# A change to a kernel

A Trainium2 kernel in raw Bass. Each change is traced through the code before it is run; then its result is given, and at the end why.

## The inputs

From the reference program:

~~~python
kernel_name = 'mk_decoder_postln_d1_seqx_r4_5ae26f'
~~~

The reference program's inputs, by name, type and shape:

~~~text
x: float32 [16, 112, 256]
ctx_768: float32 [16, 375, 192]
L0_attn_Wq: float32 [256, 256]
L0_attn_Wk: float32 [256, 64]
L0_attn_Wv: float32 [256, 64]
L0_attn_Wo: float32 [256, 256]
L0_xattn_Wq: float32 [256, 1024]
L0_xattn_Wk: float32 [192, 1024]
L0_xattn_Wv: float32 [192, 1024]
L0_xattn_Wout: float32 [1024, 256]
L0_xattn_bout: float32 [256]
L0_ffn_W1: float32 [1024, 256]
L0_ffn_b1: float32 [1024]
L0_ffn_W2: float32 [256, 1024]
L0_ffn_b2: float32 [256]
~~~

## The kernel

This version passes the check below. Parts that the changes do not touch are left out, as marked.

~~~python
from contextlib import ExitStack
import concourse.bass as bass
from concourse import mybir
F32 = mybir.dt.float32
F16 = mybir.dt.float16
ALU = mybir.AluOpType
ACT = mybir.ActivationFunctionType
AX = mybir.AxisListType
P = 128
NB, T, D = 16, 112, 256
NT = NB * T
NH_S, NG, DH_S = 16, 4, 16
NJ = NH_S // NG
DPAD = 32
SC, CD = 375, 192
NKEY = NB * SC
NH, DH = 8, 128
INNER = NH * DH
FF = 4 * D
LN_EPS = 1e-5
WSCALE = 32.0
KT = 125
NKT = NKEY // KT
GT = 4
NGRP = NKT // GT
QB = 256
NQB = NT // QB
QT = QB // P
KC = 500
NKC = NKEY // KC
QC = 448
NQC = NT // QC
VW = 2 * DH + 1
KPAD = 16
SIM_SCALE = 1.5 * DH ** -0.5
LIFT = 5.545177444479562 / SIM_SCALE
WA_Q, WA_K, WA_V = 0, NJ * P, NJ * P + P
WA_N = WA_V + NG * DH_S
CH = 1000
def build(nc, xT, x, WA, Wo, ctxT, Wq, Wk, Wv, Wout, bout, W1T, b1, W2T, b2, o_dram, out):
    with ExitStack() as top:
# ... lines 42 to 45 left out
        def credit(eng, s, n):
            eng.sem_inc(s, n)
        psum = top.enter_context(nc.psum_tensor("psum", [P, 8, 512], F32))
# ... lines 49 to 59 left out
        def counted(eng, start, end, step):
            return eng.Fori(start, end - step + 1, step)
        def chain(eng, s):
            n = [0]
            def run(ins):
                n[0] += 1
                ins.then_inc(s, 1)
                eng.wait_ge(s, n[0])
            return run
        def layer_norm(tag, to_dram=False):
            s_agg, s_sq, s_r = sem(tag + "agg"), sem(tag + "sqrt"), sem(tag + "rstd")
            s_n, s_t, s_hi, s_lo, s_cp = [sem(tag + n) for n in ("norm", "tr", "hi", "lo", "copy")]
            s_st = [sem(f"{tag}store{r}") for r in range(2)]
            with nc.Block() as block:
                @block.vector
                def _(v):
# ... lines 76 to 83 left out
                    def low(b, r):
                        v.wait_ge(s_hi, b + r + 1)
                        v.tensor_tensor(yT_lo[:, :, bass.ds((b + r) * T, T)],
                                        psum[:, r, 0:2 * T].rearrange("p (k t) -> p k t", k=2),
                                        yT_hi[:, :, bass.ds((b + r) * T, T)],
                                        ALU.subtract).then_inc(s_lo, 1)
                    def normalise(b):
                        for r in range(2):
# ... lines 92 to 96 left out
                            v.tensor_scalar(norm_buf[r][:, :], res[:, b + r, :], meanvar[:, b + r, 0:1],
                                            rstd[:, bass.ds(b + r, 1)], ALU.subtract, ALU.mult).then_inc(s_n, 1)
# ... lines 99 to 110 left out
                def _(a):
                    a.wait_ge(s_agg, NB + 1)
                    a.activation(rstd[:, :], rstd[:, :], ACT.Sqrt).then_inc(s_sq, 1)
                    if not to_dram:
                        with counted(a, 0, NB, 2) as b:
                            for r in range(2):
                                a.wait_ge(s_t, b + r + 3)
                                a.activation(yT_hi[:, :, bass.ds((b + r) * T, T)],
                                             psum[:, r, 0:2 * T].rearrange("p (k t) -> p k t", k=2),
                                             ACT.Copy).then_inc(s_hi, 1)
# ... lines 121 to 143 left out
                def _(sp):
# ... lines 145 to 148 left out
                    with counted(sp, 0, NB, 2) as b:
                        for r in range(2):
                            sp.wait_ge(s_n, b + r + 1)
                            sp.dma_start(out[bass.ds((b + r) * T, T), :], norm_buf[r][:, :]).then_inc(
# ... lines 153 to 155 left out
        with ExitStack() as ab:
# ... lines 157 to 161 left out
            wkv = {n: [sb(ab, f"w{n}_{part}", [P, INNER], F16) for part in ("hi", "lo", "s_hi", "s_lo")]
                   for n in "kv"}
            with ExitStack() as pa:
# ... lines 165 to 173 left out
                q_hi = sb(pa, "q_hi", [P, NJ, NT], F16)
                q_lo = sb(pa, "q_lo", [P, NJ, NT], F16)
# ... lines 176 to 194 left out
                tasks = [[(lambda st: st[:, :, 0:INNER], Wq.rearrange("(k p) n -> p k n", p=P))],
# ... lines 196 to 199 left out
                with nc.Block() as block:
                    @block.sync
                    def _(sp):
# ... lines 203 to 206 left out
                        for i, task in enumerate(tasks):
                            if i >= 2:
                                sp.wait_ge(s_staged, i - 1)
                            for dst, src in task:
                                sp.dma_start(dst(stage[i % 2]), src).then_inc(s_stage[i % 2], 16)
                    @block.gpsimd
                    def _(g):
# ... lines 214 to 223 left out
                        for i, task in enumerate(tasks):
# ... lines 225 to 234 left out
                            elif i in (1, 2):
                                hi, lo, s_hi, s_lo = wkv["kv"[i - 1]]
# ... lines 237 to 241 left out
                            elif i == 3:
                                hi, lo = [w[:, :, :].rearrange("p h n -> p (h n)") for w in (wout_hi, wout_lo)]
                                run(g.tensor_copy(hi, flat))
                                run(g.tensor_tensor(lo, flat, hi, ALU.subtract))
                            else:
                                c0 = (i - 4) * CH
                                hi, lo, s = [t[:, c0:c0 + CH] for t in (ctx_hi, ctx_lo, ctx_s)]
# ... lines 249 to 255 left out
                    def _(pe):
                        pe.wait_ge(s_split, 4)
                        with pe.Fori(0, NQC) as c:
                            cols = bass.ds(c * QC, QC)
# ... lines 260 to 297 left out
                        def weighted_v(b, r):
# ... lines 299 to 305 left out
                            mm.then_inc(s_av, 1)
# ... lines 307 to 341 left out
                    def _(a):
                        with a.Fori(0, NQC) as c:
                            cols = bass.ds(c * QC, QC)
                            for j in range(NJ):
                                a.wait_ge(s_pj, c * 6 + j + 1)
                                a.activation(q_hi[:, j, cols], psum[:, j, 0:QC], ACT.Copy,
                                             scale=1 / WSCALE).then_inc(s_ph, 1)
                            a.wait_ge(s_pj, c * 6 + NJ + 1)
                            a.wait_ge(s_prep, 2)
                            for g in range(NG):
                                rows32 = slice(g * DPAD, (g + 1) * DPAD)
                                a.activation(kb_hi[rows32, g, cols], psum[rows32, NJ, 0:QC], ACT.Copy,
                                             scale=1 / WSCALE).then_inc(s_ph, 1)
                        def exps(b, r):
                            u = b * 2 + r
                            a.wait_ge(s_sub, u + 3)
                            a.wait_ge(s_T, u + 1)
                            a.activation(prob[r][:, :, :], shifted[r][:, :, :], ACT.Exp,
                                         scale=DH_S ** -0.5).then_inc(s_exp, 1)
                        def copy_probT(b, r):
                            u = b * 2 + r
                            a.wait_ge(s_T, u + 3)
                            a.wait_ge(s_av, u + 1)
                            a.activation(probT[r][:, :, :].rearrange("p (c h) t -> p c (h t)", c=2),
                                         psum[0:T, 4:6, 0:4 * T], ACT.Copy).then_inc(s_ptc, 1)
                        def copy_attT(b):
                            a.wait_ge(s_at, b + 2)
                            a.activation(attT[:, :, :], psum[:, 7, 0:2 * T].rearrange("p (k t) -> p k t", k=2),
                                         ACT.Copy).then_inc(s_atc, 1)
# ... lines 371 to 387 left out
                    def _(v):
# ... lines 389 to 394 left out
                        v.tensor_scalar(wa_hi[:, :, :], wa32[:, :, :], WSCALE, None, ALU.mult).then_inc(s_split, 1)
                        v.wait_ge(s_split, 2)
                        v.tensor_tensor(yT_lo[:, :, :], x32[:, :, :], yT_hi[:, :, :],
                                        ALU.subtract).then_inc(s_split, 1)
                        v.scalar_tensor_tensor(wa_lo[:, :, :], wa32[:, :, :], WSCALE, wa_hi[:, :, :],
                                               ALU.mult, ALU.subtract).then_inc(s_split, 1)
                        credit(v, s_pl, 9)
                        v.wait_ge(s_prep, 3)
                        with v.Fori(0, NQC) as c:
                            cols = bass.ds(c * QC, QC)
                            for j in range(NJ):
                                v.wait_ge(s_ph, c * 8 + j + 1)
                                v.scalar_tensor_tensor(q_lo[:, j, cols], psum[:, j, 0:QC], 1 / WSCALE,
                                                       q_hi[:, j, cols], ALU.mult, ALU.subtract).then_inc(s_pl, 1)
                            for g in range(NG):
                                rows32 = slice(g * DPAD, (g + 1) * DPAD)
                                v.wait_ge(s_ph, c * 8 + NJ + g + 1)
                                v.scalar_tensor_tensor(kb_lo[rows32, g, cols], psum[rows32, NJ, 0:QC], 1 / WSCALE,
                                                       kb_hi[rows32, g, cols], ALU.mult,
                                                       ALU.subtract).then_inc(s_pl, 1)
                            v.wait_ge(s_pj, c * 6 + 6)
                            v.tensor_scalar(vs[:, bass.ds(c * 4, 4), :, 0:DH_S],
                                            psum[0:T, 5, 0:256].rearrange("p (b g d) -> p b g d", b=4, g=NG),
                                            1 / WSCALE, None, ALU.mult).then_inc(s_pl, 1)
                        def shift(b, r):
# ... lines 420 to 426 left out
                            for c in range(2):
                                ins = v.tensor_tensor(
                                    shifted[r][:, 4 * c:4 * c + 4, :],
                                    psum[0:T, 2 * r + c, 0:4 * T].rearrange("p (h t) -> p h t", h=4),
                                    mx[r][:, 4 * c:4 * c + 4].unsqueeze(2).broadcast_to([T, 4, T]), ALU.subtract)
                            ins.then_inc(s_sub, 1)
                        def normalise(b, r):
                            u = b * 2 + r
                            av = psum[0:T, 6, 0:8 * (DH_S + 1)].rearrange("p (h w) -> p h w", h=8)
                            v.wait_ge(s_av, u + 3)
# ... lines 437 to 439 left out
                            heads = att[:, :].rearrange("p (g j d) -> p j g d", g=NG, j=NJ)
                            for jj in range(2):
                                ins = v.tensor_tensor(
                                    heads[:, 2 * r + jj, :, :], av[:, 4 * jj:4 * jj + 4, 0:DH_S],
                                    rden[:, 4 * jj:4 * jj + 4].unsqueeze(2).broadcast_to([T, 4, DH_S]), ALU.mult)
                            ins.then_inc(s_nrm, 1)
# ... lines 446 to 464 left out
                        batch(0, first=True)
                        with v.Fori(1, NB - 1) as b:
                            batch(b)
                        batch(NB - 1, last=True)
                        residual(NB - 1)
            layer_norm("ln1_")
            with ExitStack() as pb:
                k_hi = sb(pb, "k_hi", [P, 2, NKEY + KPAD], F16)
                k_lo = sb(pb, "k_lo", [P, 2, NKEY + KPAD], F16)
                v_all = sb(pb, "v_all", [P, NKT, VW], F16)
                q_hi = sb(pb, "qx_hi", [P, 2, QB], F16)
                q_lo = sb(pb, "qx_lo", [P, 2, QB], F16)
                shifted = [sb(pb, f"sx{r}", [P, GT, QB], F32) for r in range(2)]
                e32 = [sb(pb, f"e32_{r}", [P, GT, QB], F32) for r in range(2)]
                e_hi = [sb(pb, f"e_hi{r}", [P, GT, QB], F16) for r in range(2)]
                e_lo = [sb(pb, f"e_lo{r}", [P, GT, QB], F16) for r in range(2)]
                part_max = sb(pb, "part_max", [P, QT, NKC], F32)
                row_max = sb(pb, "row_max", [P, QT], F32)
                diag = sb(pb, "diag", [P, QB], F32)
                max_b = sb(pb, "max_b", [P, QB], F32)
                o_buf = sb(pb, "o_buf", [P, QT, VW], F32)
                (s_init, s_part, s_qk, s_sub, s_e, s_hi, s_lo, s_av, s_oev, s_od, s_rm, s_dg) = [
                    sem("b_" + n) for n in ("init", "part", "qk", "sub", "e", "hi", "lo", "av", "oev",
                                            "od", "rm", "dg")]
                s_full = [sem(f"b_full{i}") for i in range(2)]
                s_free = [sem(f"b_free{i}") for i in range(2)]
                HG = NQB * NGRP
                LAST_QB = NQB - 1
                START, START_PARTS = (26, 24), 1 + NKC + NGRP
                MID, MID_PARTS = (15, 13), 3
                ENDING, ENDING_PARTS = (20, 18), 1 + NGRP
                MID7 = (14, 12)
                HEAD = [LAST_QB * MID[i] + ENDING[i] for i in range(2)]
                HEAD_PARTS = LAST_QB * MID_PARTS + ENDING_PARTS
                class Turns:
                    def __init__(self, banks=(0, 0), parts=0):
                        self.banks, self.parts = list(banks), parts
                        self.more, self.more_parts = [0, 0], 0
                    def bank(self, i):
                        self.more[i] += 1
                        return self.banks[i] + self.more[i]
# ... lines 506 to 511 stand in the diff
                def block_turns(h, qb, kind):
                    mid, parts = (MID, MID_PARTS) if kind in ("k", "v") else (MID7, 1)
# ... lines 514 to 547 stand in the diff
                            block_steps(h, qb, "k")
                        block_steps(h, LAST_QB, "v")
                    with eng.Fori(0, LAST_QB) as qb:
                        block_steps(NH - 1, qb, "m")
                    block_steps(NH - 1, LAST_QB, "")
                def start_tasks(eng, side):
                    t = Turns()
                    side(t, ("q", 0, 0), 0, 0, 0, 0)
                    with counted(eng, 0, NKC, 2) as c:
                        loop = Turns([1 + c // 2, c // 2], 1 + c)
                        for r in range(2):
                            side(loop, ("k", 1 - r, r), 0, 0, c, 0)
                    with counted(eng, 0, NGRP, 2) as c:
                        loop = Turns([7 + c // 2 * 3, 6 + c // 2 * 3], 1 + NKC + c)
                        for r in range(2):
                            for task in (("m", 0, c + r), ("m", 1, c + r), ("v", r, c + r)):
                                side(loop, task, 0, 0, 0, 0)
                    t = Turns([START[0] - 1, START[1]], START_PARTS)
                    side(t, ("b", 0, 0), 0, 0, 0, 0)
                with nc.Block() as block:
                    @block.tensor
                    def _(pe):
                        def scores(f, step, hp, np_, r):
                            pe.wait_ge(s_sub, f + 1)
                            for i in range(GT):
                                keys = bass.ds((step * GT + i) * KT, P)
                                for n, (k, q) in enumerate(((k_hi, q_hi), (k_hi, q_lo), (k_lo, q_hi))):
                                    mm = pe.matmul(psum[:, 2 * r + i // 2, (i % 2) * QB:(i % 2 + 1) * QB],
                                                   lhsT=k[:, hp, keys], rhs=q[:, np_, :],
                                                   start=(n == 0), stop=(n == 2))
                            mm.then_inc(s_qk, 1)
                        def attend(f, step, r, first=False, last=False):
                            pe.wait_ge(s_lo, f + 3)
                            for i in range(GT):
                                for t in range(QT):
                                    start, stop = first and i == 0, last and i == GT - 1
                                    hi, lo = (e_hi, VW), (e_lo, DH + 1)
                                    for n, (e, w) in enumerate((lo, hi) if stop else (hi, lo)):
                                        mm = pe.matmul(psum[:, 4 + t, 0:w], lhsT=e[r][0:KT, i, t * P:(t + 1) * P],
                                                       rhs=v_all[0:KT, step * GT + i, 0:w],
                                                       start=start and n == 0, stop=stop and n == 1)
                            mm.then_inc(s_av, 1)
                        def side(turns, task, h, n, k0, q0):
                            what, i, index = task
                            pe.wait_ge(s_free[i], turns.bank(i))
                            hd = bass.ds(h * DH, DH)
                            bank = psum[:, 6 + i, :]
                            if what == "q":
                                for x, (k, w, y) in enumerate([(k, w, y) for k in range(2) for w, y in (
                                        (wq_hi, yT_hi), (wq_hi, yT_lo), (wq_lo, yT_hi))]):
                                    mm = pe.matmul(bank[:, 0:QB], lhsT=w[:, k, hd], rhs=y[:, k, bass.ds(q0, QB)],
                                                   start=(x == 0), stop=(x == 5))
                            elif what == "k":
                                whi, wlo, wshi, wslo = wkv["k"]
                                for x, (w, y) in enumerate(((whi, ctx_hi), (whi, ctx_lo), (wlo, ctx_hi),
                                                            (wshi, ctx_s), (wslo, ctx_s))):
                                    mm = pe.matmul(bank[:, 0:KC], lhsT=w[:, hd],
                                                   rhs=y[:, bass.ds((k0 + index) * KC, KC)],
                                                   start=(x == 0), stop=(x == 4))
                            elif what == "v":
                                whi, wlo, wshi, wslo = wkv["v"]
                                for g in range(GT):
                                    keys = bass.ds((index * GT + g) * KT, P)
                                    for x, (y, w) in enumerate(((ctx_hi, whi), (ctx_hi, wlo), (ctx_lo, whi),
                                                                (ctx_s, wshi), (ctx_s, wslo))):
                                        mm = pe.matmul(bank[:, g * DH:(g + 1) * DH], lhsT=y[:, keys],
                                                       rhs=w[:, hd], start=(x == 0), stop=(x == 4))
                            elif what == "m":
                                mm = pe.matmul(bank[:, 0:KC], lhsT=q_hi[:, n & 1, i * P:(i + 1) * P],
                                               rhs=k_hi[:, h & 1, bass.ds(index * KC, KC)], start=True, stop=True)
                            else:
                                pe.wait_ge(s_dg, n + 1)
                                mm = pe.matmul(bank[:, 0:QB], lhsT=ones[:, :], rhs=diag[:, :],
                                               start=True, stop=True)
                            mm.then_inc(s_full[i], 1)
                        def block_steps(h, qb, kind):
                            n = h * NQB + qb
                            f0 = n * NGRP
                            turns = block_turns(h, qb, kind)
                            h1, q1 = (h + 1, 0) if kind == "v" else (h, qb * QB + QB)
                            def sides(tasks):
                                for task in tasks:
                                    side(turns, task, h + 1 if task[0] == "k" else h1, n + 1, qb * 2, q1)
                            def step(s, r, before, between, after):
                                sides(before)
                                if isinstance(s, int) and s >= NGRP - 2:
                                    if kind:
                                        scores(f0 + s + 2, s + 2 - NGRP, h1 & 1, (n + 1) & 1, r)
                                else:
                                    scores(f0 + s + 2, s + 2, h & 1, n & 1, r)
                                sides(between)
                                first = isinstance(s, int) and s == 0
                                if first:
                                    pe.wait_ge(s_oev, n + 1)
                                attend(f0 + s, s, r, first, isinstance(s, int) and s == NGRP - 1)
                                sides(after)
                            walk(pe, turns, kind, step)
                        credit(pe, s_av, 2)
                        pe.wait_ge(s_init, 4)
                        start_tasks(pe, side)
                        for i in range(2):
                            pe.wait_ge(s_free[i], START[i] + (1 if i else 0))
                        scores(0, 0, 0, 0, 0)
                        scores(1, 1, 0, 0, 1)
                        heads(pe, block_steps)
                    @block.scalar
                    def _(a):
                        def exps(f, r):
                            a.wait_ge(s_sub, f + 3)
                            a.wait_ge(s_lo, f + 1)
                            a.activation(e32[r][0:KT, :, :], shifted[r][0:KT, :, :], ACT.Exp,
                                         scale=SIM_SCALE).then_inc(s_e, 1)
# ... lines 660 to 704 stand in the diff
                            v.wait_ge(s_qk, f + 1)
                            v.wait_ge(s_hi, f + 1)
                            for c in range(2):
                                ins = v.tensor_tensor(
                                    shifted[r][0:KT, 2 * c:2 * c + 2, :],
# ... lines 710 to 733 stand in the diff
                                ins = v.tensor_reduce(part_max[:, i, one], bank[:, 0:KC], AX.X, ALU.max)
                            else:
                                v.wait_ge(s_free[0], number)
                                v.wait_ge(s_free[1], turns.banks[1] + turns.more[1] + 1)
                                v.tensor_reduce(row_max[:, :], part_max[:, :, :], AX.X, ALU.max).then_inc(s_rm, 1)
                                v.wait_ge(s_rm, n + 1)
                                v.tensor_tensor(diag[:, :].rearrange("p (t q) -> p t q", t=QT),
                                                ident[:, :].unsqueeze(1).broadcast_to([P, QT, P]),
                                                row_max[:, :].unsqueeze(2).broadcast_to([P, QT, P]),
                                                ALU.mult).then_inc(s_dg, 1)
                                v.wait_ge(s_full[i], number)
                                ins = v.tensor_scalar(max_b[:, :], bank[:, 0:QB], -LIFT, None, ALU.add)
                            ins.then_inc(s_free[i], 1)
                            if what == "b":
                                v.wait_ge(s_free[i], number + 1)
                        def block_steps(h, qb, kind):
                            n = h * NQB + qb
                            f0 = n * NGRP
                            turns = block_turns(h, qb, kind)
                            h1 = h + 1 if kind == "v" else h
                            def sides(tasks):
                                for task in tasks:
                                    side(turns, task, h + 1 if task[0] == "k" else h1, n + 1, qb * 2, 0)
                            def step(s, r, before, between, after):
                                sides(before)
                                spread = [t for t in between if t[0] == "b"]
                                sides(spread)
                                if kind or not (isinstance(s, int) and s >= NGRP - 2):
                                    shift(f0 + s + 2, r)
                                sides([t for t in between if t[0] != "b"])
                                sides(after)
                            walk(v, turns, kind, step)
                        credit(v, s_sub, 2)
                        for i in range(2):
                            credit(v, s_free[i], 1)
                        for t in (k_hi, k_lo):
                            v.memset(t[:, :, NKEY:NKEY + KPAD], 0.0).then_inc(s_init, 1)
                        v.memset(v_all[:, :, DH:DH + 1], 1.0).then_inc(s_init, 1)
                        v.memset(part_max[:, :, :], 0.0).then_inc(s_init, 1)
                        v.wait_ge(s_init, 4)
                        start_tasks(v, side)
                        shift(0, 0)
                        shift(1, 1)
                        heads(v, block_steps)
                    @block.gpsimd
                    def _(g):
                        credit(g, s_lo, 2)
                        with counted(g, 0, NH * HG, 2) as f:
                            for r in range(2):
                                g.wait_ge(s_hi, f + (r + 3))
                                g.tensor_tensor(e_lo[r][0:KT, :, :], e32[r][0:KT, :, :], e_hi[r][0:KT, :, :],
                                                ALU.subtract).then_inc(s_lo, 1)
                    @block.sync
                    def _(sp):
                        credit(sp, s_od, 16)
                        with sp.Fori(0, NH) as h:
                            with sp.Fori(0, NQB) as qb:
                                sp.wait_ge(s_oev, h * NQB + qb + 2)
                                sp.dma_start(o_dram[bass.ds(qb * QB, QB), bass.ds(h * VW, VW)].rearrange(
                                    "(t p) w -> p t w", p=P), o_buf[:, :, :]).then_inc(s_od, 16)
                        sp.wait_ge(s_od, NH * NQB * 16 + 16)
        with ExitStack() as cd:
# ... lines 796 to 800 left out
            with ExitStack() as pc:
                w32 = [sb(pc, f"w32_{i}", [P, 2 * FF], F32) for i in range(2)]
                below = [sb(pc, f"below{i}", [P, 2 * FF], F32) for i in range(2)]
                scale, above_of, below_of = [sb(pc, n, [P, 2], F32) for n in ("scale", "above_of", "below_of")]
                sum_p = sb(pc, "sum_p", [P, 2], F32)
                raw = [sb(pc, f"raw{r}", [T, NH, VW], F32) for r in range(2)]
                o_sum = [sb(pc, f"o_sum{r}", [T, NH, DH], F32) for r in range(2)]
                rden = [sb(pc, f"rden_c{r}", [T, NH], F32) for r in range(2)]
                oT_hi = [sb(pc, f"oT_hi{r}", [P, NH, T], F16) for r in range(2)]
                oT_lo = [sb(pc, f"oT_lo{r}", [P, NH, T], F16) for r in range(2)]
                s_w, s_bias, s_b1, s_b2 = sem("c_w"), sem("c_bias"), sem("c_b1"), sem("c_b2")
                s_raw = [sem(f"c_raw{r}") for r in range(2)]
                (s_below, s_ab, s_tot, s_t, s_seed, s_rd, s_sum, s_on, s_tr, s_hi, s_lo, s_wp, s_add, s_bn) = [
                    sem("c_" + n) for n in ("below", "ab", "tot", "t", "seed", "rd", "sum", "on", "tr", "hi", "lo",
                                            "wp", "add", "bn")]
                with nc.Block() as block:
                    @block.sync
                    def _(sp):
                        def load_raw(b):
                            for r in range(2):
                                sp.wait_ge(s_on, b + (r + 1))
                                sp.dma_start(raw[r][:, :, :].rearrange("p h w -> p (h w)"),
                                             o_dram[bass.ds((b + r) * T, T), :]).then_inc(s_raw[r], 16)
# ... lines 824 to 831 left out
                        with counted(sp, 2, NB, 2) as b:
# ... lines 833 to 836 left out
                    def _(g):
                        def add_parts(b):
                            for r in range(2):
                                g.wait_ge(s_raw[r], b * 8 + 16)
                                g.wait_ge(s_tr, b + (r + 1))
                                g.tensor_tensor(o_sum[r][:, :, :], raw[r][:, :, 0:DH], raw[r][:, :, DH + 1:VW],
# ... lines 843 to 845 left out
                        with g.Fori(0, NB) as b:
                            g.tensor_tensor(res[:, b, :], res[:, b, :], bout_b[:, :], ALU.add).then_inc(s_seed, 1)
                        with counted(g, 2, NB, 2) as b:
# ... lines 849 to 854 left out
                    def _(v):
# ... lines 856 to 860 left out
                        def thresholds():
                            v.wait_ge(s_tot, 1)
                            v.tensor_scalar(scale[:, :], psum[:, 7, 0:2], 1.0 / (D * FF), 1e-8,
                                            ALU.mult, ALU.max).then_inc(s_t, 1)
                            v.wait_ge(s_t, 1)
                            v.tensor_scalar(above_of[:, :], scale[:, :], 0.5, None, ALU.mult).then_inc(s_t, 1)
                            v.tensor_scalar(below_of[:, :], scale[:, :], -0.5, None, ALU.mult).then_inc(s_t, 1)
                        def ternary():
                            for i in range(2):
                                v.wait_ge(s_below, i + 1)
                                wt = (w1t, w2t)[i][:, :, :].rearrange("p k n -> p (k n)")
                                v.scalar_tensor_tensor(wt, w32[i][:, :], above_of[:, i:i + 1], below[i][:, :],
                                                       ALU.is_gt, ALU.subtract).then_inc(s_ab, 1)
                        def normalise(b, r):
                            v.wait_ge(s_raw[r], b * 8 + 16)
                            v.reciprocal(rden[r][:, :], raw[r][:, :, DH]).then_inc(s_rd, 1)
                            v.wait_ge(s_rd, b + (r + 1))
                            v.wait_ge(s_sum, b + (r + 1))
                            v.tensor_tensor(o_sum[r][:, :, :], o_sum[r][:, :, :],
                                            rden[r][:, :].unsqueeze(2).broadcast_to([T, NH, DH]),
                                            ALU.mult).then_inc(s_on, 1)
                        def low(b, r):
                            v.wait_ge(s_hi, b + (r + 1))
                            v.tensor_tensor(oT_lo[r][:, :, :].rearrange("p (c h) t -> p c (h t)", c=2),
                                            psum[:, 2 * r:2 * r + 2, 0:4 * T],
                                            oT_hi[r][:, :, :].rearrange("p (c h) t -> p c (h t)", c=2),
                                            ALU.subtract).then_inc(s_lo, 1)
                        def residual(b, r):
                            v.wait_ge(s_wp, b + (r + 3))
                            v.scalar_tensor_tensor(res[:, b + r, :], psum[0:T, 4 + r, 0:D], 1 / WSCALE,
                                                   res[:, b + r, :], ALU.mult, ALU.add).then_inc(s_add, 1)
# ... lines 892 to 914 left out
                    def _(a):
                        with counted(a, 0, NB, 2) as b:
                            for r in range(2):
                                a.wait_ge(s_tr, b + (r + 3))
                                a.wait_ge(s_wp, b + (r + 1))
                                a.activation(oT_hi[r][:, :, :].rearrange("p (c h) t -> p c (h t)", c=2),
                                             psum[:, 2 * r:2 * r + 2, 0:4 * T], ACT.Copy).then_inc(s_hi, 1)
# ... lines 922 to 951 left out
            with ExitStack() as pd:
# ... lines 953 to 958 left out
                with nc.Block() as block:
                    @block.tensor
                    def _(pe):
                        credit(pe, s_f2, NI)
                        with pe.Fori(0, NQC) as c:
                            cols = bass.ds(c * QC, QC)
# ... lines 965 to 987 left out
                    def _(v):
# ... lines 989 to 991 left out
                        with v.Fori(0, NQC) as c:
                            v.wait_ge(s_f2, c * NI + NI)
                            for f in range(NF):
# ... lines 995 to 997 left out
                                v.tensor_tensor(hT_lo[:, f, :], h32[f % 2][:, :], hT_hi[:, f, :],
                                                ALU.subtract).then_inc(s_hl, 1)
# ... lines 1000 to 1038 left out
~~~

## The check

Each version is built for the chip and then run in the instruction-level simulator with its race detector on. The run must end, and the outputs must be finite and agree with the reference within bounds. A version can fail by a data race, a semaphore race, a deadlock, NaN or inf, wrong values, a read of memory that it has not written, or a refusal by the build. The simulator fills memory that was never written with NaN and refuses most reads of bytes that still belong to an earlier tile.

## Change 1, to the kernel above

~~~diff
--- before.py
+++ after.py
@@ -506,6 +506,10 @@
                     def part(self):
                         self.more_parts += 1
                         return self.parts + self.more_parts
+                    def save(self):
+                        return self.banks, self.parts, list(self.more), self.more_parts
+                    def restore(self, saved):
+                        self.banks, self.parts, self.more, self.more_parts = saved
                     def skip(self, banks, parts):
                         self.banks = [self.banks[i] + banks[i] for i in range(2)]
                         self.parts = self.parts + parts
@@ -514,34 +518,40 @@
                     return Turns([START[i] + h * HEAD[i] + qb * mid[i] for i in range(2)],
                                  START_PARTS + h * HEAD_PARTS + qb * parts)
                 def walk(eng, turns, kind, step):
-                    if not kind:
-                        early = [[], [], [], []]
+                    def m(bank, piece):
+                        return [("m", bank, piece)]
+                    def v(bank, tile_group):
+                        return [("v", bank, tile_group)] if kind == "v" else []
+                    q, spread = [("q", 0, 0)], [("b", 0, 0)]
+                    if kind == "v":
+                        early = [(q, [], v(1, 0)), (m(0, 0), m(1, 0), v(0, 1)),
+                                 (m(1, 1), m(0, 1), v(1, 2)), (m(0, 2), m(1, 2), v(0, 3))]
                     else:
-                        early = [[("k", 1, 0)] if kind == "k" else [],
-                                 ([("k", 0, 1)] if kind == "k" else []) + [("m", 0, 0), ("m", 1, 0)],
-                                 [("m", 0, 1), ("m", 1, 1)], [("m", 0, 2), ("m", 1, 2)]]
+                        k = [[("k", i, 1 - i)] if kind == "k" else [] for i in range(2)]
+                        early = [(q, k[1], []), (k[0], m(1, 0), m(0, 0)),
+                                 (m(1, 1), m(0, 1), []), (m(1, 2), m(0, 2), [])]
                     for s in range(4):
-                        tasks = early[s] + ([("v", s % 2, s)] if kind == "v" else [])
-                        only_v = tasks[:1] == [("v", s % 2, s)]
-                        step(s, s % 2, [("q", 0, 0)] if s == 0 and kind else [],
-                             [] if only_v else tasks[:1], tasks if only_v else tasks[1:])
-                    pairs = 3
-                    with eng.Fori(0, pairs) as j:
-                        done = (turns.banks, turns.parts, list(turns.more), turns.more_parts)
-                        per = [0, 0] if not kind else [4, 4] if kind == "v" else [3, 3]
-                        per_parts = 2 if kind == "v" else 0
-                        turns.skip([j * per[0], j * per[1]], j * per_parts)
-                        for r in range(2):
-                            s, p = j * 2 + (4 + r), j * 3 + 3
-                            tasks = [("m", 0, p), ("m", 1, p), ("m", 0, p + 1)] if r == 0 else \
-                                [("m", 1, p + 1), ("m", 0, p + 2), ("m", 1, p + 2)]
-                            v = [("v", r, s)] if kind == "v" else []
-                            step(s, r, [], tasks[:1] if kind else [], (tasks[1:] if kind else []) + v)
-                        turns.banks, turns.parts, turns.more, turns.more_parts = done
-                        turns.skip([pairs * n for n in per], pairs * per_parts)
-                    for s in (10, 11):
-                        step(s, s % 2, [], [("b", 0, 0)] if s == 10 and kind else [],
-                             [("v", s % 2, s)] if kind == "v" else [])
+                        step(s, s % 2, *(early[s] if kind else ([], [], [])))
+                    trips = 3
+                    per = [0, 0] if not kind else [4, 4] if kind == "v" else [3, 3]
+                    per_parts = 2 if kind == "v" else 0
+                    with eng.Fori(0, trips) as j:
+                        saved = turns.save()
+                        turns.skip([j * n for n in per], j * per_parts)
+                        s, p = j * 2 + 4, j * 3 + 3
+                        if kind == "v":
+                            step(s, 0, m(1, p), m(0, p), m(1, p + 1) + v(0, s))
+                            step(s + 1, 1, m(1, p + 2), m(0, p + 1), v(1, s + 1) + m(0, p + 2))
+                        elif kind:
+                            step(s, 0, m(1, p), m(0, p), m(1, p + 1))
+                            step(s + 1, 1, m(0, p + 1), m(1, p + 2), m(0, p + 2))
+                        else:
+                            step(s, 0, [], [], [])
+                            step(s + 1, 1, [], [], [])
+                        turns.restore(saved)
+                    turns.skip([trips * n for n in per], trips * per_parts)
+                    step(10, 0, [], spread if kind else [], v(1, 10))
+                    step(11, 1, [], [], v(0, 11))
                 def heads(eng, block_steps):
                     with eng.Fori(0, NH - 1) as h:
                         with eng.Fori(0, LAST_QB) as qb:
@@ -660,45 +670,20 @@
                             a.wait_ge(s_av, f + 1)
                             a.activation(e_hi[r][0:KT, :, :], shifted[r][0:KT, :, :], ACT.Exp,
                                          scale=SIM_SCALE).then_inc(s_hi, 1)
-                        def side(turns, task, h, n, k0, q0):
-                            what, i, index = task
-                            number = turns.bank(i)
-                            if what not in "qkv":
-                                return
-                            if what == "q":
-                                dst, src = q_hi[:, n & 1, :], psum[:, 6 + i, 0:QB]
-                            elif what == "k":
-                                dst = k_hi[:, h & 1, bass.ds((k0 + index) * KC, KC)]
-                                src = psum[:, 6 + i, 0:KC]
-                            else:
-                                dst = v_all[0:KT, bass.ds(index * GT, GT), 0:DH]
-                                src = psum[0:KT, 6 + i, :].rearrange("p (g d) -> p g d", g=GT)
-                            a.wait_ge(s_full[i], number)
-                            a.activation(dst, src, ACT.Copy, scale=1 / WSCALE).then_inc(s_part, 1)
-                        def block_steps(h, qb, kind):
-                            n = h * NQB + qb
-                            f0 = n * NGRP
-                            turns = block_turns(h, qb, kind)
-                            h1 = h + 1 if kind == "v" else h
-                            def sides(tasks):
-                                for task in tasks:
-                                    side(turns, task, h + 1 if task[0] == "k" else h1, n + 1, qb * 2, 0)
-                            def step(s, r, before, between, after):
-                                sides(before)
-                                if kind or not (isinstance(s, int) and s >= NGRP - 2):
-                                    exps(f0 + s + 2, r)
-                                sides(between)
-                                sides(after)
-                            walk(a, turns, kind, step)
-                            a.wait_ge(s_av, f0 + NGRP + 2)
+                        def block_steps(n, groups):
+                            with counted(a, 2, groups, 2) as s:
+                                for r in range(2):
+                                    exps(n * NGRP + s + r, r)
+                            a.wait_ge(s_av, n * NGRP + NGRP + 2)
                             a.wait_ge(s_od, n * 16 + 16)
                             a.activation(o_buf[:, :, :], psum[:, 4:6, 0:VW], ACT.Copy).then_inc(s_oev, 1)
                         credit(a, s_hi, 2)
                         credit(a, s_oev, 1)
-                        start_tasks(a, side)
                         exps(0, 0)
                         exps(1, 1)
-                        heads(a, block_steps)
+                        with a.Fori(0, NH * NQB - 1) as n:
+                            block_steps(n, NGRP + 2)
+                        block_steps(NH * NQB - 1, NGRP)
                     @block.vector
                     def _(v):
                         def shift(f, r):
@@ -710,24 +695,25 @@
                                     psum[0:KT, 2 * r + c, :].rearrange("p (i q) -> p i q", i=2),
                                     max_b[0:KT, :].unsqueeze(1).broadcast_to([KT, 2, QB]), ALU.subtract)
                             ins.then_inc(s_sub, 1)
-                        def low(dst, src, hi):
-                            return v.scalar_tensor_tensor(dst, src, 1 / WSCALE, hi, ALU.mult, ALU.subtract)
+                        def split(turns, dst_hi, dst_lo, src):
+                            v.tensor_scalar(dst_hi, src, 1 / WSCALE, None, ALU.mult).then_inc(s_part, 1)
+                            v.wait_ge(s_part, turns.part())
+                            return v.scalar_tensor_tensor(dst_lo, src, 1 / WSCALE, dst_hi, ALU.mult, ALU.subtract)
                         def side(turns, task, h, n, k0, q0):
                             what, i, index = task
                             number = turns.bank(i)
                             bank = psum[:, 6 + i, :]
                             if what in "qkv":
-                                v.wait_ge(s_part, turns.part())
+                                v.wait_ge(s_full[i], number)
                             if what == "q":
-                                ins = low(q_lo[:, n & 1, :], bank[:, 0:QB], q_hi[:, n & 1, :])
+                                ins = split(turns, q_hi[:, n & 1, :], q_lo[:, n & 1, :], bank[:, 0:QB])
                             elif what == "k":
                                 cols = bass.ds((k0 + index) * KC, KC)
-                                ins = low(k_lo[:, h & 1, cols], bank[:, 0:KC], k_hi[:, h & 1, cols])
+                                ins = split(turns, k_hi[:, h & 1, cols], k_lo[:, h & 1, cols], bank[:, 0:KC])
                             elif what == "v":
                                 tiles4 = bass.ds(index * GT, GT)
-                                ins = low(v_all[0:KT, tiles4, DH + 1:VW],
-                                          psum[0:KT, 6 + i, :].rearrange("p (g d) -> p g d", g=GT),
-                                          v_all[0:KT, tiles4, 0:DH])
+                                ins = split(turns, v_all[0:KT, tiles4, 0:DH], v_all[0:KT, tiles4, DH + 1:VW],
+                                            psum[0:KT, 6 + i, :].rearrange("p (g d) -> p g d", g=GT))
                             elif what == "m":
                                 v.wait_ge(s_full[i], number)
                                 one = slice(index, index + 1) if isinstance(index, int) else bass.ds(index, 1)
~~~

### Trace

**1. The diff, hunk by hunk.**
- Hunk 1 adds `save` and `restore` to `Turns` (`banks`, `parts`, `more`, `more_parts`).
- Hunk 2 rewrites `walk`. The tasks q, k, m and b on PSUM banks 6 and 7 get new slots (before, between, after), and these and the v tasks a new order. This affects `s_free`, `s_full`, `s_part`, `q_hi`, `k_hi` and `v_all`.
- Hunk 3 removes the ScalarE `side` and its `start_tasks`. A counted `exps` loop and the `o_buf` copy remain (`s_hi`, `s_e`, `s_oev`).
- Hunk 4 replaces `low` by `split` on VectorE: `tensor_scalar` writes the high half, then `scalar_tensor_tensor` writes the low half. `s_part` is now incremented and waited on by VectorE.

**2. Do the turn counts still match the constants?** NKC = 12, NGRP = 12, NQB = 7.
- Kind "k", bank 0: q 1, k 1, m 12 (3 early, 3 trips × 3), b 1, so 15. Bank 1: k 1, m 12, so 13. This is `MID` (15, 13), with 3 parts.
- Kind "v", bank 0: q 1, m 12, v(1), v(3), v(4), v(6), v(8), v(11), b 1, so 20. Bank 1: 12 + 6 = 18. Parts are 1 + 12 = 13. This is `ENDING`.
- Kind "m": (14, 12), 1 part, which is `MID7`.

Per trip, "v" uses 4 and 4 turns and 2 parts; the others use 3 and 3. The m pieces are 0..2 early and p = 3, 6, 9 with p, p+1, p+2 for each bank, so each piece occurs once. `skip` assigns new lists, so the `banks` held by `save` stay intact. The counts agree.

**3. Is `split` legal and ordered?** It has one PSUM input, and the other tensor is `dst_hi` in SBUF. The output is F16 in SBUF. `v.wait_ge(s_part, turns.part())` stands between the write of `dst_hi` and its read. The Trainium skill's VectorE page says that a same-engine read after a write needs such a semaphore, and this is one. At the start, q uses part 1, the k loop uses 1+c+1 and 1+c+2 (2..13), and the v loop 14..25; `START_PARTS` is 25. `s_free` rises only with the low-half instruction, issued after that wait, so the bank is not handed back while the first read is pending. ScalarE no longer reads banks 6 and 7.

**4. ScalarE loop.** `counted(a, 2, 14, 2)` is `Fori(2, 13, 2)`, so s = 2, 4, .., 12 and f runs from f0+2 to f0+13. The last block has groups = 12: s = 2..10, f up to f0+11. The last exps before the copy, f0+13, waits `s_sub` ≥ f0+16 (shift f0+13), `s_av` ≥ f0+14 (attend f0+11) and `s_lo` ≥ f0+14 (low part f0+11). PE issues scores(f0+13) before attend(f0+11), and attend(f0+11) needs exps(f0+11), which is earlier. No cycle appears.

**5. Is `v_all` overwritten too early or read too early?** Every v task is in the after slot, and PE's `step` calls `attend` before `sides(after)`. The write waits `s_full`, and the TensorE page states that matmuls complete in program order, so attend(s) has finished reading group s. In the next block, kind "k" waits bank 0 through q and bank 1 through k(1,0) before attend(0), which covers v(0,11) and v(1,10). For kind "m", group 0 came from v(1,0), and later bank 1 turns of the same block already waited for it. This closes.

**6. The b task.** At step 10 VectorE runs b before its shift. It waits `s_free[0]` ≥ number and `s_free[1]` ≥ banks+more+1, so every `part_max` column is written. v(1,10) comes afterwards on both engines. PE's scores(f0+12) waits only for shift(f0+10). This holds.

**7. Does each m read `q_hi` after q was evacuated?** Task q at block n writes `q_hi[:, (n+1) & 1, :]` from bank 0 on VectorE, and that evacuation raises `s_free[0]`. Task m reads `lhsT=q_hi[:, n & 1, i * P:(i + 1) * P]`, where the n passed in is n+1, and waits only `pe.wait_ge(s_free[i], turns.bank(i))`. So PE must take another bank 0 turn after q before its first m on bank 1.
- Kind "v": step 1 begins with m(0,0) on bank 0. With q as turn base+1, m(0,0) waits `s_free[0]` ≥ base+2, and with the credit of 1 that is q's evacuation. Then m(1,0) is safe.
- Kind "k": step 1's before slot is k[0] = ("k", 0, 1) on bank 0, and its wait is the same base+2. Then m(1,0) is safe.
- Kind "m" (head 7, blocks qb = 0..5): `k = [[("k", i, 1 - i)] if kind == "k" else [] ...]` gives two empty lists. Early becomes (q, [], []), ([], m(1,0), m(0,0)). After q the next side task on PE is m(1,0), on bank 1.

**8. Does another wait order it?** Take the first such block, h = 7, qb = 0: n = 49, f0 = 588. `block_turns` gives base bank 1 = 24 + 7·HEAD[1], where HEAD[1] = 6·13 + 18 = 96, so 696. m(1,0) waits `s_free[1]` ≥ 697. With the credit, that is the 696th bank 1 evacuation, from the previous block, which VectorE performs before q.

PE's other waits between q and m(1,0) are these:
- scores(590) waits `s_sub` ≥ 591.
- attend(588) waits `s_lo` ≥ 591, low part 588, and `s_oev` ≥ 50, block 48's copy.
- scores(591) waits `s_sub` ≥ 592. With the credit of 2 this is shift(589).

VectorE issues shift(589) at step 11 of block 48, and only then q's split at step 0 of block 49. Shift(590), which follows the split, gives `s_sub` 593, which PE does not await here. ScalarE's and GpSimd's work for 588 depends only on shift(588). None of the waits follows the q evacuation.

So VectorE's write of `q_hi[:, 0, 128:256]` (n+1 = 50) and PE's read of it in m(1,0) are unordered. m(0,0) in the after slot waits `s_free[0]`, but that comes too late. In the version before, early[1] began with ("m", 0, 0), whose bank 0 wait covered m(1,0).

**9. Remaining places.** The k writes go to `k_hi[(h+1) & 1]`, last read by the previous head, and `s_full` orders them. `q_lo` is first read by scores(f0+12) at step 10, after many bank 0 waits.

**10. Weighing.** Counts, slots and ScalarE's order hold. The fault is the kind "m" step 1, where m(1,0) reads `q_hi` with only a bank 1 wait. In practice the evacuation may finish first, which would leave the values right, but nothing enforces it. No cycle or build refusal was found ahead of it. The forecast is that the race detector reports VectorE's write of `q_hi` against PE's read in the last head.

Verdict before the run: it fails with a data race (chance of passing: 6 in 100).

### Result

The version failed with a data race.

~~~text
RaceCondition: Single-core race (core 0)
READ(qx_hi) without proper synchronization with prior op WRITE(qx_hi) which is DVE instruction #3336, but this READ is only synchronized with DVE instructions through #3335.
Prior Instruction I-5366 : DVE TensorScalarPtr out=[dt.float16@qx_hi_set:R[DVE_tmp_5364][[512, 128], [1, 256]]] in=[dt.float32@psum_set+3072:[[4096, 128], [1, 256]], 0.03125] op0=AluOpType.mult reverse0=False op1=AluOpType.bypass reverse1=False apply_transpose=False is_tensor_scalar_addr=False is_scalar_tensor_tensor=False is_tensor_tensor_scan=False negate_second_output=False  update:S[b_part]++1
Current Instruction I-3629 :  PE Matmult out=[dt.float32@psum_set+3584:[[4096, 128], [1, 500]]] in=[dt.float16@k_hi_set+6016:[[12032, 128], [1, 500]], dt.float16@qx_hi_set:R[PE_tmp_3627][[512, 128], [1, 128]]] start_tensor_calc=True stop_tensor_calc=True tile_size=(128, 128) tile_position=(0, 0)  update:S[b_full1]++1
~~~

## Trying a fix

Steps 7 and 8 found this fault. The message's write from `psum_set+3072` (bank 6) is q's `tensor_scalar`; its read into `psum_set+3584` (bank 7), with `k_hi_set+6016`, is `m(1, 0)` in head 7. A repair must take a later bank 0 turn first.

~~~diff
--- before.py
+++ after.py
@@ -529,5 +529,5 @@
                     else:
                         k = [[("k", i, 1 - i)] if kind == "k" else [] for i in range(2)]
-                        early = [(q, k[1], []), (k[0], m(1, 0), m(0, 0)),
+                        early = [(q, k[1], []), (k[0], m(0, 0), m(1, 0)),
                                  (m(1, 1), m(0, 1), []), (m(1, 2), m(0, 2), [])]
                     for s in range(4):
~~~

With the swap, m(0,0) waits for q's evacuation of bank 0 in kind "m" and for the later k(0,1) in kind "k", so m(1,0) follows the write of `q_hi`. Each bank keeps its order and its number of turns. The m(1,0) now stands behind attend(f0+1), which needs only shift(f0+1), issued earlier, so no cycle arises. A second fault hidden by the first remains the main risk. Chance of passing: 90 in 100.

The patched version passed the check.

The pass confirms that a bank 0 turn ahead of m(1,0) cures the fault; the patched version was not run on a chip. Kind "k" gives up the change's order unneeded: k(0,1) already protected it. "A repair must take" is too strong: a PE wait on `s_part` for q's write would also order it. "needs only shift(f0+1)" is false: attend(f0+1) waits on `s_lo`, so also on ScalarE and GpSimd.

## Why change 1 failed

A bank's release semaphore orders an SBUF operand only if the count that the reader waits for includes an increment ordered after the operand's write. The rule comes from the code and from the Trainium skill's architecture page: engines synchronise only through semaphores. Before the change, a bank 0 m task stood first and protected these lines. The order is missing on a chip too, where a late write could put stale queries into the row maximum; not run.

The trace in hindsight. The forecast was right, and by the reported cause. Steps 7 and 8 decided it, and their counts hold: 24 + 7·96 = 696, so the wait is for 697; scores(591) needs 592, which is shift(589). Step 7's "must take another bank 0 turn" is too strong in the same way as the try's sentence. Step 8's "depends only on shift(588)" is false: exps(588) also waits for low part 586 and attend(586). Both come before q's write, so the finding stands.

The turn totals (15, 13), (20, 18), (14, 12) and the 25 starting parts also recount correctly. Step 1 names no v task as swapping banks; v(0) to v(3), v(10) and v(11) swap, which the totals in step 2 already include. Step 1 is also wrong that q and b get new slots: both keep theirs, as does k(1, 0).

The message does not print the block, so qb = 0 as first occurrence is likely. The patched version, which keeps the ScalarE and `split` hunks, bears out steps 3 to 6 for the simulator only.

To carry over. When tasks on two banks are reordered, list for each task kind which bank's release semaphore orders the shared SBUF operand. Check that a further turn on that bank, after the writer's own, or another wait ordered after the write precedes the first reader in every variant, including those whose optional tasks are empty.
